# A change to a kernel

A Trainium2 kernel in raw Bass. Each change is traced through the code before it is run; then its result is given, and at the end why.

## The inputs

The reference program's inputs, by name, type and shape:

~~~text
L0_attn_x: float32 [4, 1024, 128]
L0_attn_conv_w: float32 [3, 128]
L0_attn_W_bc: float32 [128, 32]
L0_attn_b_bc: float32 [32]
L0_attn_W_dt: float32 [128, 8]
L0_attn_b_dt: float32 [8]
L0_attn_W_dtp: float32 [8, 128]
L0_attn_b_dtp: float32 [128]
L0_attn_A_log: float32 [128, 16]
L0_attn_Dcoeff: float32 [128]
L0_ffn_w_gate: float32 [352, 128]
L0_ffn_w_up: float32 [352, 128]
L0_ffn_w_down: float32 [128, 352]
~~~

## The kernel

This version passes the check below. Parts that the changes do not touch are left out, as marked.

~~~python
import concourse.bass as bass
from concourse import mybir
from contextlib import ExitStack
fp32 = mybir.dt.float32
bf16 = mybir.dt.bfloat16
u16 = mybir.dt.uint16
ALU = mybir.AluOpType
ACT = mybir.ActivationFunctionType
AX = mybir.AxisListType
BATCH, LENGTH, D = 4, 1024, 128
N = 16
RANK = 8
# ... lines 13 to 16 left out
STATES = 4
E = 128 // STATES
QUADS = D // E
SETS = N // STATES
GROUPS = SETS * QUADS
# ... lines 22 to 41 left out
AT = {
    "pe x": 0, "pe conv": (1, 2), "pe z": 4, "pe B": (11, 15, 3, 7), "pe C": (7, 8, 9, 10),
    "pe sum": (7, 11, 15, 2), "pe r": 2, "pe xq": 13, "pe tiles": 14, "pe hq": 2, "pe down": (5, 6),
    "act x": 1, "act tanh": 3, "act dt": 5, "act C": (8, 9, 10, 11),
# ... lines 46 to 56 left out
PREP_MM, PREP_EVAC = 3 + SETS, 1 + SETS
# ... lines 58 to 61 left out
class Unit:
# ... lines 63 to 68 left out
    def beyond(self, n):
        return self.first >= n
# ... lines 71 to 74 left out
def later(s, a, k, ahead, p):
    k += ahead
    unit, k, p = (s, k, p) if k < GROUPS else (a, k - GROUPS, 1 - p)
    return (unit, k, p) if unit is not None else None
class Order:
# ... lines 80 to 83 left out
    def mark(self, instruction):
        self.n += 1
        return instruction.then_inc(self.semaphore, 1)
    def need(self, n=None):
        self.engine.wait_ge(self.semaphore, self.u.at(self.per_unit, self.n if n is None else n))
def over(t, n):
    return t.rearrange("p (a t) -> p a t", a=1).broadcast_to([t.shape[0], n, t.shape[1]])
def build(nc, x, conv_w, w_bc, b_bc, w_dt, b_dt, w_dtp, b_dtp, a_log, dcoeff, w_gate, w_up, w_down, out):
# ... lines 92 to 95 left out
    with ctx:
# ... lines 97 to 101 left out
        def sem(name):
            return ctx.enter_context(nc.semaphore(name))
# ... lines 104 to 106 left out
        wbc_rep = sb("wbc_rep", [128, 2, SETS, 128])
        bbc_rep = sb("bbc_rep", [128, 2, SETS])
# ... lines 109 to 116 left out
        aneg = sb("aneg", [128, QUADS, SETS])
# ... lines 118 to 120 left out
        tap_diag = sb("tap_diag", [128, 3, 128])
# ... lines 122 to 136 left out
        c_rep = [sb(f"c_rep{h}", [128, SETS, UNIT]) for h in range(2)]
# ... lines 138 to 164 left out
                         [sb(f"{name}_norm", [128, width]), sb(f"{name}_magic", [128, lines * ROW * BLOCK], bf16)])
        qx = quant_buffers("qx", TILES * D)
        qh = quant_buffers("qh", TILES * INNER)
        x_square = sb("x_square", [128, TILES * D // BLOCK + 1, BLOCK + 2], bf16)
        def flat(t):
            return t.rearrange("p q d -> p (q d)")
        wraw, wquant = flat(hidden[:])[:, 0:WCOLS], flat(hq[:])[:, 0:WCOLS]
        spare = flat(states[0][:])
        in_use = 3 * TILES * INNER + TILES * 3 * 128
        tail_blocks = spare[:, in_use:in_use + TILES * 3 * INNER // BLOCK]\
            .rearrange("p (q n b) -> p q n b", q=TILES, n=3)
        tail_norm, tail_magic, tail_hq = (
            spare[:, i * TILES * INNER:(i + 1) * TILES * INNER].rearrange("p (q d) -> p q d", q=TILES) for i in range(3))
        tail_hq_t = spare[:, 3 * TILES * INNER:3 * TILES * INNER + TILES * 3 * 128]\
            .rearrange("p (q t) -> p q t", q=TILES)
        tail_q = [Quant([tail_blocks[:, i, n, :] for n in range(3)],
                        [tail_norm[:, i], tail_magic[:, i, 0:INNER // 2].bitcast(bf16)])
                  for i in range(TILES)]
        ps_decay = [pb(f"ps_decay{j}", [128, UNIT]) for j in range(DECAYS)]
        ps_b = pb("ps_b", [128, UNIT])
        ps_y = pb("ps_y", [128, UNIT])
        ps_prep = pb("ps_prep", [128, UNIT])
        ps_f1 = pb("ps_f1", [128, 512])
        ps_f2 = pb("ps_f2", [128, 512])
        last_gate = (ps_f1, ps_decay[0], ps_b, ps_f1)
        last_up = (ps_f2, ps_decay[2], ps_y, ps_f2)
        last_turn = (ps_decay[1], ps_decay[0], ps_decay[1], ps_decay[0])
        last_down = (ps_decay[2], ps_b, ps_y, ps_f1)
        taps_in = sem("taps_in")
        z_in = sem("z_in")
        vec_in = sem("vec_in")
        alog_in = sem("alog_in")
# ... lines 197 to 202 stand in the diff
        db_half = sem("db_half")
        w_magic_done = sem("w_magic_done")
        w_code_order = sem("w_code_order")
        selectors = sem("selectors")
        z_weights = sem("z_weights")
        z_ready = sem("z_ready")
        scan_ready = sem("scan_ready")
        setup_order = sem("setup_order")
        wq_ready = sem("wq_ready")
        wt_ready = sem("wt_ready")
        wt_taken = sem("wt_taken")
        x_in = [sem(f"x_in{h}") for h in range(2)]
        halo_in = [sem(f"halo_in{h}") for h in range(2)]
        prep_mm = sem("prep_mm")
        prep_evac = sem("prep_evac")
        tanh_done = sem("tanh_done")
        u_done = sem("u_done")
        dt_out = sem("dt_out")
        dt_done = sem("dt_done")
        dtx_done = sem("dtx_done")
        dt_in = [sem(f"dt_in{c}") for c in range(QUADS)]
        b_mm = sem("b_mm")
        decay_done = sem("decay_done")
        db_done = sem("db_done")
        scan_done = sem("scan_done")
        product_done = sem("product_done")
        sum_done = sem("sum_done")
        res_done = sem("res_done")
        gate_order = sem("gate_order")
        gate_mm = sem("gate_mm")
        up_mm = sem("up_mm")
        var_done = [sem(f"var_done{n}") for n in range(2)]
# ... lines 235 to 280 left out
        def _(sp):
            def load(a, o):
                unit = a.at(1)
                if a.beyond(2):
# ... lines 285 to 287 left out
            def load_halo(a, o):
                row = a.at(UNIT, -1 if o else UNIT)
                if a.beyond(2):
                    sp.wait_ge(sum_done, a.at(SETS, 1 - 2 * SETS))
# ... lines 292 to 327 left out
            def step(a, s, f, g, h, p):
                if a is not None:
                    if a.beyond(2):
# ... lines 331 to 333 left out
                if h is not None:
# ... lines 335 to 343 left out
        def _(act):
            channels = a_log.rearrange("(c a e) k -> c a e k", c=QUADS, a=1)
            for c in range(QUADS):
                act.dma_start(alog[:, c, :], channels[c].broadcast_to([STATES, E, N])).then_inc(alog_in, 16)
            act.wait_ge(setup_order, 1)
            nc.scalar.activation(table_in[:, 0:1], x_feat[0][:, 0:1], ACT.Exp)
            def decay(s, k, p):
                m, c = k // QUADS, k % QUADS
                if m == 0:
                    act.wait_ge(dt_in[c], s.at(16 * STATES, 16 * STATES))
                if s.beyond(1) or BANK_BEFORE[k] >= 0:
                    act.wait_ge(scan_done, s.at(GROUPS, BANK_BEFORE[k] + 1))
                nc.scalar.activation(ps_decay[BANK_OF[k]][:], dt_rep[p][:, c, 0, :], ACT.Exp,
                                     scale=aneg[:, c, m:m + 1]).then_inc(decay_done, 1)
            def head(a):
                act.wait_ge(prep_mm, 1)
                nc.scalar.activation(x_feat[0][:, 1:UNIT + 1], ps_prep[:], ACT.Copy).then_inc(prep_evac, PREP_EVAC)
                act.wait_ge(conv_done, 1)
                nc.scalar.activation(tanh_c[:], conv_0, ACT.Tanh).then_inc(tanh_done, 1)
                act.wait_ge(alog_in, 16 * QUADS)
                nc.scalar.activation(aexp[:].rearrange("p c k -> p (c k)"), alog[:].rearrange("p c k -> p (c k)"),
                                     ACT.Exp).then_inc(scan_ready, 1)
                act.wait_ge(scan_ready, 1)
                for n in range(STATES):
                    rows = slice(n * E, (n + 1) * E)
                    nc.scalar.activation(aneg[rows], aexp[rows].rearrange("p c (m n) -> p n c m", n=STATES)[:, n],
                                         ACT.Copy, scale=-1.0).then_inc(scan_ready, 1)
                act.wait_ge(z_ready, 2)
                nc.scalar.activation(table_in[:, 1:2], bz[:], ACT.Softplus)
                act.wait_ge(prep_mm, PREP_MM)
                nc.scalar.activation(dtx[:, 0, :], ps_prep[:], ACT.Softplus, bias=bz[:]).then_inc(dt_out, 1)
                act.wait_ge(dtx_done, 1)
# ... lines 376 to 387 stand in the diff
                                     bias=bbc_rep[:, 1, m:m + 1]).then_inc(head_c_done, 1)
            def setup_weights(slot):
                if slot == 7:
                    act.wait_ge(wt_ready, 1)
                    nc.scalar.activation(gate_t[:], ps_f1[:, 0:INNER], ACT.Copy, scale=CODE_SCALE).then_inc(wt_taken, 1)
                    act.wait_ge(wt_ready, 2)
                    nc.scalar.activation(up_t[:], ps_f2[:, 0:INNER], ACT.Copy, scale=CODE_SCALE).then_inc(wt_taken, 1)
                if slot == 10:
                    act.wait_ge(wt_ready, 3)
                    for j, (_, rows) in enumerate(CHUNKS):
                        nc.scalar.activation(down_t[0:rows, j, :], ps_f1[0:rows, j * D:(j + 1) * D], ACT.Copy,
                                             scale=CODE_SCALE / HIDDEN_SCALE).then_inc(wt_taken, 1)
            def prep(a, o, slot):
                if slot == AT["act x"]:
                    act.wait_ge(prep_mm, a.at(PREP_MM, 1))
                    if a.beyond(2):
                        act.wait_ge(sum_done, a.at(SETS, 1 - 2 * SETS))
                    nc.scalar.activation(x_feat[o][:, 1:UNIT + 1], ps_prep[:], ACT.Copy).then_inc(prep_evac, 1)
                if slot == AT["act tanh"]:
                    act.wait_ge(prep_mm, a.at(PREP_MM, 2))
                    if a.beyond(1):
                        act.wait_ge(u_done, a.at(1))
                    nc.scalar.activation(tanh_c[:], ps_prep[:], ACT.Tanh).then_inc(tanh_done, 1)
                if slot == AT["act dt"]:
                    act.wait_ge(prep_mm, a.at(PREP_MM, 3))
                    act.wait_ge(dtx_done, a.at(1))
                    for c in range(QUADS):
                        act.wait_ge(dt_in[c], a.at(16 * STATES))
                    nc.scalar.activation(dtx[:, 0, :], ps_prep[:], ACT.Softplus, bias=bz[:]).then_inc(dt_out, 1)
                    nc.scalar.activation(ps_prep[:], ps_prep[:], ACT.Softplus, bias=bz[:]).then_inc(dt_done, 1)
                if slot in AT["act C"]:
                    m = AT["act C"].index(slot)
                    act.wait_ge(prep_mm, a.at(PREP_MM, 4 + m))
                    if m == 0 and a.beyond(2):
                        act.wait_ge(product_done, a.at(PAIRS, -PAIRS))
                    nc.scalar.activation(c_rep[o][:, m, :], ps_prep[:], ACT.Identity,
                                         bias=bbc_rep[:, 1, m:m + 1]).then_inc(prep_evac, 1)
            def variance(u, n, tile):
                if u.beyond(1):
# ... lines 427 to 433 left out
            def gate(f, slot):
                if slot == AT["act r"]:
                    act.wait_ge(sum_done, f.at(SETS, SETS))
                    nc.scalar.activation(r_feat[:], ps_y[:], ACT.Copy).then_inc(res_done, 1)
                if slot == AT["act x1"]:
                    act.wait_ge(rstd_done[0], f.at(1, 1))
                    if f.beyond(X1):
# ... lines 441 to 448 left out
                if 0 <= slot - AT["act tiles"] < TILES:
                    i = slot - AT["act tiles"]
                    act.wait_ge(gate_mm, f.at(2 + TILES, 3 + i))
                    if f.beyond(1) or i >= 2:
# ... lines 453 to 455 left out
            def square_x(f):
                act.wait_ge(x_norm_done, f.at(1, 1))
                if f.beyond(1):
                    act.wait_ge(x_magic_done, f.at(1))
                nc.scalar.activation(x_square[:, 0:TILES * D // BLOCK, 0:BLOCK], blocked(qx.norm[:]), ACT.Square,
                                     scale=SQUARE_SCALE).then_inc(x_square_done, 1)
            def square_h(g):
                act.wait_ge(h_norm_done, g.at(1, 1))
                nc.scalar.activation(qh.magic[:], qh.norm[:], ACT.Square, scale=SQUARE_SCALE).then_inc(h_square_done, 1)
            def down(h, o, slot, bank):
                for j in range(len(CHUNKS)):
                    if slot == AT["act hq"] + j:
                        rows = CHUNKS[j][1]
                        act.wait_ge(down_mm, h.at(4, 1 + j))
                        nc.scalar.activation(hq_t[0:rows, j, :], bank[0:rows, :], ACT.Copy).then_inc(hq_evac, 1)
                if slot == AT["act variance"]:
                    act.wait_ge(down_mm, h.at(4, 4))
                    variance(h, 1, lambda i: bank[:, i * D:(i + 1) * D])
                if slot == AT["act y"]:
                    normalised(h, o, lambda i: bank[:, i * D:(i + 1) * D])
            def normalised(h, o, tile, n=1, uses=0):
                act.wait_ge(rstd_done[n], h.at(1, 1 + uses))
                if h.beyond(2):
                    act.wait_ge(stored[o], h.nth(16))
                for i in range(TILES):
                    last = nc.scalar.activation(
                        y_out[o][:, i * D:(i + 1) * D], tile(i), ACT.Copy, scale=norm_bufs[n][2][:, i:i + 1])
                last.then_inc(y_done, 1)
            def step(a, s, f, g, h, p):
                for k in range(GROUPS):
                    at = later(s, a, k, AHEAD, p)
                    if at:
# ... lines 488 to 495 stand in the diff
                    if g is not None:
                        gate(g, k + GROUPS)
                    if a is not None and k == AT["act tanh"]:
                        prep(a, 1 - p, k)
                    if f is not None and k == AT["act r variance"]:
                        act.wait_ge(gate_mm, f.at(2 + TILES, 1))
                        variance(f, 0, r_tile)
                    if f is not None and k == AT["act x square"]:
                        square_x(f)
                    if g is not None and k == AT["act h square"]:
# ... lines 506 to 512 stand in the diff
            def tail(f, g, h, p):
                def r_of_last(i):
                    return ps_decay[0][:, i * D:(i + 1) * D]
                def tanh(i):
                    act.wait_ge(last_gate_mm, i + 1)
                    if i < 2:
                        act.wait_ge(silu_done, f.at(TILES, i - 1))
                    else:
                        act.wait_ge(last_silu, i - 1)
                    nc.scalar.activation(gate_tanh[:, i % 2, :], last_gate[i][:, 0:INNER], ACT.Tanh,
                                         scale=0.5).then_inc(last_tanh, 1)
                def square(i):
                    if i < TILES - 1:
                        act.wait_ge(last_norm, i + 1)
                    else:
                        act.wait_ge(end_norm, 1)
                    nc.scalar.activation(tail_q[i].magic, tail_q[i].norm, ACT.Square,
                                         scale=SQUARE_SCALE).then_inc(last_square, 1)
                def evacuate(i):
                    act.wait_ge(last_turned, i + 1)
                    rows = CHUNKS[2][1]
                    nc.scalar.activation(tail_hq_t[:, i, 0:256], last_turn[i][:, 0:256], ACT.Copy).then_inc(last_evac, 1)
                    nc.scalar.activation(tail_hq_t[0:rows, i, 256:384], last_turn[i][0:rows, 256:384],
                                         ACT.Copy).then_inc(last_evac, 1)
                down(h, p, AT["act hq"] + 2, ps_prep)
                gate(f, AT["act r"])
                gate(g, AT["act tiles"] + 2)
                act.wait_ge(last_r_mm, 1)
                variance(f, 0, r_of_last)
                gate(g, AT["act tiles"] + 3)
                act.wait_ge(rstd_done[0], f.at(1, 1))
                act.wait_ge(down_mm, f.at(4, 4 - 4 * X1))
# ... lines 545 to 554 left out
                tanh(0)
                tanh(1)
                tanh(2)
                square(0)
                tanh(3)
# ... lines 560 to 579 left out
        def _(pool):
# ... lines 581 to 589 left out
            def times_c(s, j, p):
                pool.wait_ge(scan_done, s.at(GROUPS, 2 * j + 2))
                if j % SET_PAIRS == 0 and not s.beyond(1):
# ... lines 593 to 595 left out
                if j % SET_PAIRS == 0 and (s.beyond(1) or j >= PRODUCTS):
                    pool.wait_ge(sum_done, s.at(SETS, (j - PRODUCTS) // SET_PAIRS + 1))
# ... lines 598 to 600 left out
            def norm(u, n):
# ... lines 602 to 604 left out
                orders[n].mark(nc.gpsimd.tensor_tensor(var_eps[:], var[:], eps[:], ALU.add))
                orders[n].need()
                nc.gpsimd.tensor_tensor(rstd[:], var_eps[:], power[:], ALU.pow).then_inc(rstd_done[n], 1)
            def code_sum(order, u, b, width, magic_done):
                order.unit(u)
                pool.wait_ge(magic_done, u.at(1, 1))
                order.mark(nc.gpsimd.tensor_tensor(b.norm[:, 0:width], b.norm[:, 0:width], b.magic[:, 0:width], ALU.add))
            def code_sub(order, b, width):
                order.need()
                order.mark(nc.gpsimd.tensor_tensor(b.norm[:, 0:width], b.norm[:, 0:width], b.magic[:, 0:width],
                                                   ALU.subtract))
            def gate(f, slot):
# ... lines 617 to 622 left out
                if slot == AT["pool xq"]:
# ... lines 624 to 626 left out
                    if f.beyond(1):
# ... lines 628 to 630 left out
            def quant(g, slot, coded=0):
# ... lines 632 to 639 left out
                if slot == AT["pool hq"]:
# ... lines 641 to 644 left out
                    if g.beyond(1):
# ... lines 646 to 648 left out
            def step(a, s, f, g, h, p):
                for k in range(GROUPS):
                    if s is not None and k % 2 and (a is not None or k < GROUPS - 1):
                        times_c(s, k // 2, p)
                    if a is None and k == LAST_HQ:
                        quant(g, AT["pool hq"], 1)
                    elif g is not None and (a is not None or k < LAST_HQ):
                        quant(g, k)
                    if h is not None:
                        quant(h, k + GROUPS)
                    if f is not None:
                        gate(f, k)
                    if h is not None and k == AT["pool norm"]:
# ... lines 662 to 699 left out
        def _(dve):
            setup = Order(dve, setup_order, 0)
# ... lines 702 to 705 left out
            setup.unit(Unit(0))
            setup.mark(nc.vector.memset(x_feat[0][:, 0:1], 0.0))
            setup.mark(nc.vector.memset(x_feat[1][:, UNIT + 1:UNIT + 2], 0.0))
            setup.mark(nc.vector.memset(wraw[96:128, 2 * D:3 * D], 0.0))
            setup.mark(nc.vector.memset(wraw[96:128, 5 * D:6 * D], 0.0))
            setup.mark(nc.vector.memset(qx.amax[:], 1.0))
            setup.mark(nc.vector.memset(x_square[:, TILES * D // BLOCK, :], 0.0))
# ... lines 713 to 737 left out
            for n in range(STATES):
                rows = slice(n * E, (n + 1) * E)
                setup.mark(nc.vector.tensor_copy(bbc_rep[rows].rearrange("p k m -> p (k m)"),
# ... lines 741 to 745 left out
            setup.mark(nc.vector.tensor_scalar(dskip1[:], dskip[:], 1.0, None, ALU.add))
            setup.need()
            nc.vector.tensor_scalar(skip_diag[:], ident[:], dskip1[:], None, ALU.mult).then_inc(selectors, 1)
# ... lines 749 to 752 left out
            def quant_op(n, src, dst, b, width, twice=1.0):
                blocks = width // BLOCK
                wide = b is qx or b is qh and width == TILES * INNER
                amax = b.amax[:].rearrange("p a r -> p (a r)") if b is qh else b.amax
                magic, norm = b.magic[:, 0:width], b.norm[:, 0:width]
                if n == 0 and wide:
                    return rows_of_amax(b, src, slice(0, blocks // ROW))
                if n == 0:
                    return nc.vector.tensor_reduce(out=amax[:, 0:blocks], in_=blocked(src), axis=AX.X,
                                                   op=ALU.max, apply_absolute_value=True)
                if n == 1 and wide:
                    return nc.vector.tensor_scalar(b.scale[:].rearrange("p (a r) -> p a r", r=ROW), b.amax[:, :, 0:ROW],
                                                   1.0 / (6.0 * TIE_DOWN), 1e-12 * twice, ALU.mult, ALU.max)
                if n == 1:
                    return nc.vector.tensor_scalar(b.scale[:, 0:blocks], amax[:, 0:blocks], 1.0 / (6.0 * TIE_DOWN),
                                                   1e-12 * twice, ALU.mult, ALU.max)
                if n == 2:
                    return nc.vector.reciprocal(b.inv[:, 0:blocks], b.scale[:, 0:blocks])
                if n == 3:
                    return nc.vector.tensor_tensor(blocked(norm), blocked(src), spread_out(b.inv[:, 0:blocks]),
                                                   ALU.mult)
                if n == 4:
                    high = norm.bitcast(u16).rearrange("p (w two) -> p w two", two=2)[:, :, 1]
                    return nc.vector.tensor_scalar(magic.bitcast(u16), high, EXPONENT, None, ALU.bitwise_and)
                if n == 5:
                    return nc.vector.tensor_scalar(magic, magic, 1.0, MAGIC, ALU.max, ALU.mult)
                if n == 9:
                    square, to = (x_square[:, :, 0:BLOCK], blocked(b.magic[:, 0:width + BLOCK])) if b is qx \
                        else (b.magic[:], b.magic[:])
                    return nc.vector.tensor_scalar(to, square, MAGIC_LOW, MAGIC_HIGH, ALU.add, ALU.min)
                if n == 6:
                    return nc.vector.tensor_tensor(norm, norm, magic, ALU.add)
                if n == 7:
                    return nc.vector.tensor_tensor(norm, norm, magic, ALU.subtract)
                return nc.vector.tensor_tensor(blocked(dst), blocked(norm), spread_out(b.scale[:, 0:blocks]),
                                               ALU.mult)
            def head():
                dve.wait_ge(dt_out, 1)
# ... lines 791 to 797 stand in the diff
                    last = quant_op(n, wraw, wquant, qh, WCOLS)
                    if n < 5:
                        setup.mark(last)
                    else:
                        last.then_inc(w_magic_done, 1)
            def half_times_b(part):
                cs = slice(2 * part, 2 * part + 2)
                dve.wait_ge(b_mm, 1)
                for c in range(QUADS)[cs]:
                    dve.wait_ge(dt_in[c], 16 * STATES)
                nc.vector.scalar_tensor_tensor(
                    out=db[0][:, cs], in0=over(ps_b[:], 2), scalar=bbc_rep[:, 0, 0:1], in1=dt_rep[0][:, cs, 1, :],
                    op0=ALU.add, op1=ALU.mult).then_inc(db_done if part else db_half, 1)
            def times_b(s, m, p):
                dve.wait_ge(b_mm, s.at(SETS, m + 1))
                if m == 0:
                    for c in range(QUADS):
                        dve.wait_ge(dt_in[c], s.at(16 * STATES, 16 * STATES))
                if s.beyond(1) or m >= DB:
                    dve.wait_ge(scan_done, s.at(GROUPS, QUADS * (m - DB + 1)))
                nc.vector.scalar_tensor_tensor(
                    out=db[m % DB][:], in0=over(ps_b[:], QUADS), scalar=bbc_rep[:, 0, m:m + 1], in1=dt_rep[p][:, :, 1, :],
                    op0=ALU.add, op1=ALU.mult).then_inc(db_done, 1)
            def scan(s, k, p):
                ring = states[p].shape[1]
                if p == 1 and k >= ring:
                    dve.wait_ge(product_done, s.at(PAIRS, (k - ring) // 2 + 1))
                elif s.beyond(2):
                    dve.wait_ge(product_done, s.at(PAIRS, (k - ring - GROUPS) // 2 + 1))
                dve.wait_ge(decay_done, s.at(GROUPS, k + 1))
                if k < 2 and not s.beyond(1):
                    dve.wait_ge(db_half, 1)
                else:
                    dve.wait_ge(db_done, s.at(SETS, k // QUADS + 1))
# ... lines 832 to 836 left out
            def prep(a, o, slot):
                if slot == AT["dve dtx"]:
                    dve.wait_ge(dt_done, a.at(1))
                    for c in range(QUADS):
                        dve.wait_ge(dt_in[c], a.at(16 * STATES))
                    nc.vector.tensor_tensor(dtx[:, 1, :], ps_prep[:], x_feat[o][:, 1:UNIT + 1],
                                            ALU.mult).then_inc(dtx_done, 1)
            def u_of(a, o):
                dve.wait_ge(tanh_done, a.at(1, 1))
                if a.beyond(2):
                    dve.wait_ge(b_mm, a.at(SETS, -SETS))
# ... lines 848 to 850 left out
            def gate(f, slot, early):
                src = flat(x1[f.first % X1][:])
                for n in [n for n, place in AT["dve x quant"].items() if place == (slot, early)]:
                    if n == 0:
                        order_g.unit(f)
                        dve.wait_ge(x1_done, f.at(1, 1))
                        if f.beyond(1):
                            dve.wait_ge(xq_done, f.at(1))
                    elif n == 5:
                        dve.wait_ge(x_square_done, f.at(1, 1))
                        if f.beyond(1):
# ... lines 862 to 870 left out
                    else:
                        order_g.mark(last)
                if 0 <= slot - AT["dve tiles"] < TILES and not early:
                    i = slot - AT["dve tiles"]
                    if i == 0 and f.beyond(1):
# ... lines 876 to 884 left out
            def quant(g, slot, early, coded=False):
                for n in [n for n, place in AT["dve h quant"].items() if place == (slot, early)]:
                    if n == 0:
                        order_q.unit(g)
                        dve.wait_ge(hidden_done, g.at(TILES, TILES))
                        if g.beyond(1):
# ... lines 891 to 898 left out
                    elif n == 5:
                        last.then_inc(h_magic_done, 1)
                        assert order_q.n == DVE_QUANT, order_q.n
                        if coded:
                            dve.wait_ge(h_magic_done, g.at(1, 1))
                            codes.mark(quant_op(6, None, None, qh, TILES * INNER))
                            codes.need()
                            quant_op(7, None, None, qh, TILES * INNER).then_inc(h_code_done, 1)
                    else:
                        order_q.mark(last)
            def step(a, s, f, g, h, p):
                for k in range(GROUPS):
                    at = later(s, a, k, LEAD, p) if (k + LEAD) % QUADS == 0 else None
                    if k == 2 and not s.beyond(1):
# ... lines 913 to 915 left out
                    if k == 4 and not s.beyond(1):
                        times_b(s, 1, p)
                    if k == AT["dve u"] and a is not None:
                        u_of(a, 1 - p)
                    for early in (True, False):
                        if not early and s is not None:
                            scan(s, k, p)
                        if g is not None:
                            gate(g, k + GROUPS, early)
                            quant(g, k, early, a is None)
                        if f is not None:
                            gate(f, k, early)
                    if a is not None:
                        prep(a, 1 - p, k)
            def tail(f, g, h, p):
                def last_product():
# ... lines 932 to 934 left out
                    dve.wait_ge(sum_done, f.at(SETS, (j - PRODUCTS) // SET_PAIRS + 1))
# ... lines 936 to 938 left out
                def amax_of_hidden():
# ... lines 940 to 946 left out
                    order_q.mark(rows_of_amax(qh, src, slice(most, TILES * INNER // BLOCK // ROW)))
                def x_of_last():
# ... lines 949 to 952 left out
                    order_g.mark(quant_op(0, src, None, qx, TILES * D))
                    order_g.need()
                    order_g.mark(quant_op(1, src, None, qx, TILES * D))
# ... lines 956 to 963 left out
                    codes.mark(quant_op(6, src, None, qx, TILES * D))
                    codes.need()
                    codes.mark(quant_op(7, src, None, qx, TILES * D))
# ... lines 967 to 969 left out
                def hidden_of_last(i):
# ... lines 971 to 981 left out
                    codes.mark(quant_op(0, hidden[:, i, :], None, tail_q[i], INNER, HIDDEN_SCALE))
                    codes.need()
                    codes.mark(quant_op(1, None, None, tail_q[i], INNER, HIDDEN_SCALE))
                    codes.need()
                    quant_op(2, None, None, tail_q[i], INNER, HIDDEN_SCALE).then_inc(last_inv, 1)
                def code(i):
                    dve.wait_ge(last_square, i + 1)
                    codes.mark(quant_op(9, None, None, tail_q[i], INNER, HIDDEN_SCALE))
# ... lines 990 to 997 left out
                order_q.mark(quant_op(1, None, None, qh, TILES * INNER, HIDDEN_SCALE))
# ... lines 999 to 1002 left out
                hidden_of_last(0)
                hidden_of_last(1)
                code(0)
                hidden_of_last(2)
                code(1)
                hidden_of_last(3)
                end = TILES - 1
                dve.wait_ge(last_inv, end + 1)
                quant_op(3, hidden[:, end, :], None, tail_q[end], INNER).then_inc(end_norm, 1)
                code(2)
                code(3)
                dve.wait_ge(last_sum, end + 1)
                codes.mark(quant_op(7, None, None, tail_q[end], INNER, HIDDEN_SCALE))
                codes.need()
                quant_op(8, None, tail_hq[:, end], tail_q[end], INNER).then_inc(end_hq, 1)
            head()
            half_times_b(0)
            run(step, tail)
        @block.tensor
        def _(pe):
            pe.wait_ge(masks, 2)
            def head(a):
                pe.wait_ge(x_in[0], 16)
                for i in range(TILES):
                    last = nc.tensor.transpose(ps_prep[:, i * 128:(i + 1) * 128], x_tok[0][:, i, :], ident[:])
                last.then_inc(prep_mm, 1)
                pe.wait_ge(z_in, 16 * 4)
                nc.tensor.matmul(ps_f1[:, 0:D], wdt_t, wdtp, start=True, stop=True)
                nc.tensor.matmul(ps_f1[:, D:D + 1], wdtp, bdt[:], start=True, stop=True).then_inc(z_weights, 1)
                pe.wait_ge(prep_evac, PREP_EVAC)
                pe.wait_ge(z_ready, 2)
                pe.wait_ge(u_done, 1)
# ... lines 1035 to 1041 stand in the diff
                nc.tensor.matmul(ps_y[:], wbc_rep[:, 1, m], u_feat[0][:], start=True, stop=True).then_inc(head_c, 1)
            def setup_weights(slot):
                if slot == 6:
                    pe.wait_ge(wq_ready, 1)
                    pe.wait_ge(z_ready, 2)
                    for i, bank in enumerate((ps_f1, ps_f2)):
                        for j, (start, rows) in enumerate(CHUNKS):
                            last = nc.tensor.transpose(bank[:, start:start + rows],
                                                       wquant[0:rows, (i * 3 + j) * D:(i * 3 + j + 1) * D],
                                                       ident[0:rows, 0:rows])
                        last.then_inc(wt_ready, 1)
                if slot == 9:
                    pe.wait_ge(wt_taken, 1)
                    for j, (start, rows) in enumerate(CHUNKS):
                        last = nc.tensor.matmul(ps_f1[0:rows, j * D:(j + 1) * D],
                                                wquant[:, 6 * D + start:6 * D + start + rows], center[:],
                                                start=True, stop=True)
                    last.then_inc(wt_ready, 1)
            def sum_states(s, m, p):
                if m == 0 and s.beyond(1):
                    pe.wait_ge(res_done, s.at(1))
                elif m == 0:
                    pe.wait_ge(head_c_done, SETS)
                pe.wait_ge(product_done, s.at(PAIRS, (m + 1) * SET_PAIRS))
                if m == 0:
                    for c in range(QUADS):
                        nc.tensor.matmul(ps_y[c * E:(c + 1) * E, :], skip_diag[:, c * E:(c + 1) * E],
                                         x_feat[p][:, 1:UNIT + 1], start=True, stop=False)
                for c in range(QUADS):
                    last = nc.tensor.matmul(ps_y[c * E:(c + 1) * E, :], gather[:],
                                            product[:, (m * SET_PAIRS + c // 2) % PRODUCTS, c % 2, :],
                                            start=False, stop=(m == SETS - 1))
                last.then_inc(sum_done, 1)
            def prep(a, o, slot):
                if slot == AT["pe x"]:
                    pe.wait_ge(x_in[o], a.nth(16, 16))
                    pe.wait_ge(prep_evac, a.at(PREP_EVAC))
                    if not a.beyond(2):
                        pe.wait_ge(dt_out, 1)
                    for i in range(TILES):
                        last = nc.tensor.transpose(ps_prep[:, i * 128:(i + 1) * 128], x_tok[o][:, i, :], ident[:])
                    last.then_inc(prep_mm, 1)
# ... lines 1084 to 1089 stand in the diff
                        last = nc.tensor.matmul(ps_prep[:], tap_diag[:, tap], x_feat[o][:, tap:tap + UNIT],
                                                start=(tap == 0), stop=(tap == 2))
                    if tap == 2:
                        last.then_inc(prep_mm, 1)
                if slot == AT["pe z"]:
                    pe.wait_ge(u_done, a.at(1, 1))
                    nc.tensor.matmul(ps_prep[:], wz[:], u_feat[o][:], start=True, stop=True).then_inc(prep_mm, 1)
                if slot in AT["pe C"]:
                    m = AT["pe C"].index(slot)
                    if m == 0:
                        pe.wait_ge(dtx_done, a.at(1, 1))
                    else:
                        pe.wait_ge(prep_evac, a.at(PREP_EVAC, 1 + m))
                    nc.tensor.matmul(ps_prep[:], wbc_rep[:, 1, m], u_feat[o][:], start=True, stop=True)\
                      .then_inc(prep_mm, 1)
            def spread_b(u, m, o):
                if u.beyond(1) or m:
                    pe.wait_ge(db_done, u.at(SETS, m))
                nc.tensor.matmul(ps_b[:], wbc_rep[:, 0, m], u_feat[o][:], start=True, stop=True).then_inc(b_mm, 1)
            def gate(f, slot):
                if slot == AT["pe r"]:
                    pe.wait_ge(res_done, f.at(1, 1))
                    if f.beyond(1):
                        pe.wait_ge(silu_done, f.at(TILES))
                    else:
                        pe.wait_ge(wt_taken, 5)
                    for i in range(TILES):
                        last = nc.tensor.matmul(ps_f1[:, i * D:(i + 1) * D], r_feat[:, i * 128:(i + 1) * 128],
                                                center[:], start=True, stop=True)
                    last.then_inc(gate_mm, 1)
                if slot == AT["pe xq"]:
                    pe.wait_ge(x1_done, f.at(1, 1))
# ... lines 1122 to 1125 left out
                if 0 <= slot - AT["pe tiles"] < TILES:
# ... lines 1127 to 1135 left out
                    elif f.beyond(2):
                        pe.wait_ge(y_done, f.at(1, -1))
                    elif f.beyond(1):
                        pe.wait_ge(hidden_done, f.at(TILES))
                    nc.tensor.matmul(ps_f2[:, 0:INNER], xq_t[:, i * 128:(i + 1) * 128], up_t[:],
                                     start=True, stop=True).then_inc(up_mm, 1)
            def project(bank, columns, x1_tile, hq_chunk):
                nc.tensor.matmul(bank[:, columns], ident[:], x1_tile, start=True, stop=False)
                for j, (_, rows) in enumerate(CHUNKS):
                    last = nc.tensor.matmul(bank[:, columns], hq_chunk(j, rows), down_t[0:rows, j, :],
                                            start=False, stop=(j == 2))
                return last
            def down(h, slot, bank, bank_free=None):
                for j, (start, rows) in enumerate(CHUNKS):
                    if slot == AT["pe hq"] + j:
                        if j == 0:
                            pe.wait_ge(hq_done, h.at(1, 1))
                            if bank_free is not None:
                                pe.wait_ge(*bank_free)
                        else:
                            pe.wait_ge(hq_evac, h.at(3, j))
                        for i in range(TILES):
                            last = nc.tensor.transpose(bank[0:rows, i * 128:(i + 1) * 128],
                                                       hq[:, i, start:start + rows], ident[:])
                        last.then_inc(down_mm, 1)
                if slot in AT["pe down"]:
                    n = AT["pe down"].index(slot)
                    each = TILES // len(AT["pe down"])
                    if n == 0:
                        pe.wait_ge(hq_evac, h.at(3, 3))
                    for i in range(n * each, (n + 1) * each):
                        last = project(bank, slice(i * D, (i + 1) * D), x1[h.first % X1][:, i, :],
                                       lambda j, rows: hq_t[0:rows, j, i * 128:(i + 1) * 128])
                    if i == TILES - 1:
# ... lines 1170 to 1178 stand in the diff
                            spread_b(a, m, 1 - p)
                        if slot == k and m >= 2 and s is not None:
                            spread_b(s, m, p)
                    for m, slot in enumerate(AT["pe sum"]):
                        if slot == k and m < SETS - 1 and s is not None:
                            sum_states(s, m, p)
                        if slot == k and m == SETS - 1 and f is not None:
                            sum_states(f, m, 1 - p)
                    if s is not None and not s.beyond(1):
                        setup_weights(k)
                    if a is not None and k == AT["pe conv"][-1]:
                        prep(a, 1 - p, k)
                    if g is not None:
                        gate(g, k + GROUPS)
                    if f is not None:
                        gate(f, k)
                    if h is not None:
                        down(h, k, ps_f2, (hidden_done, g.at(TILES, TILES)))
                    if a is not None and k != AT["pe conv"][-1]:
                        prep(a, 1 - p, k)
                    elif k >= LAST_TURN:
                        down(g, k - LAST_TURN + AT["pe hq"], ps_prep, (prep_evac, UNITS * PREP_EVAC))
            def tail(f, g, h, p):
                def r_of_last():
                    pe.wait_ge(res_done, f.at(1, 1))
                    pe.wait_ge(scan_done, UNITS * GROUPS)
                    for i in range(TILES):
                        last = nc.tensor.matmul(ps_decay[0][:, i * D:(i + 1) * D], r_feat[:, i * 128:(i + 1) * 128],
                                                center[:], start=True, stop=True)
                    last.then_inc(last_r_mm, 1)
                def x_of_last():
                    pe.wait_ge(x1_done, f.at(1, 1))
# ... lines 1211 to 1214 left out
                def gate_of_last(i):
                    gate_free, up_free = (((silu_done, f.at(TILES)), (hidden_done, f.at(TILES))),
                                          ((x1_done, f.at(1, 1)), (scan_done, UNITS * GROUPS)),
                                          ((db_done, UNITS * SETS), (res_done, f.at(1, 1))),
# ... lines 1219 to 1244 left out
                sum_states(f, SETS - 1, p)
# ... lines 1246 to 1285 left out
~~~

## The check

Each version is built for the chip and then run in the instruction-level simulator with its race detector on. The run must end, and the outputs must be finite and agree with the reference within bounds. A version can fail by a data race, a semaphore race, a deadlock, NaN or inf, wrong values, a read of memory that it has not written, or a refusal by the build. The simulator fills memory that was never written with NaN and refuses most reads of bytes that still belong to an earlier tile. The race detector takes semaphore waits and drains, with what follows from them, as order. Queue order serves between TensorE's matmuls and transposes, except in the row-tile case below; on another engine it does not order a compute instruction's write after an earlier compute instruction's read, whatever the distance. It also counts as data races, when nothing orders them, two engines on one PSUM bank and 32-partition quadrant, reads included; two matmuls from different row tiles of one tiling mode into one bank and quadrant; and two Pool instructions in which different Q7 cores both read or both write the same 16 partitions, the cores being counted from each operand's start partition. A wait on an engine's compute instruction covers its earlier compute instructions. Most reads of SBUF or PSUM bytes last written under another tensor's name are refused, padding included.

## Change 1, to the kernel above

~~~diff
--- before.py
+++ after.py
@@ -197,6 +197,7 @@
         w_in = sem("w_in")
         masks = sem("masks")
         conv_order = sem("conv_order")
+        tap_diag_done = sem("tap_diag_done")
         conv_done = sem("conv_done")
         head_c = sem("head_c")
         head_c_done = sem("head_c_done")
@@ -376,12 +377,14 @@
                 act.wait_ge(dt_out, 1)
                 for n in range(STATES):
                     act.dma_start(dt_rep[0][n * E:(n + 1) * E, 1], dtx[E:2 * E]).then_inc(dt_in[1], 16)
+                act.wait_ge(selectors, 1)
+                c_of_first(0)
                 nc.scalar.activation(table_in[:, 2:3], bz[:], ACT.Exp)
                 act.wait_ge(scan_ready, 1 + STATES)
-                act.wait_ge(selectors, 1)
+                c_of_first(1)
                 for k in range(AHEAD):
                     decay(a, k, 0)
-                c_of_first(0)
+                c_of_first(2)
             def c_of_first(m):
                 act.wait_ge(head_c, m + 1)
                 nc.scalar.activation(c_rep[0][:, m, :], ps_y[:], ACT.Identity,
@@ -488,8 +491,9 @@
                         decay(*at)
                     if s is not None:
                         if not s.beyond(1):
-                            if k < SETS - 1:
-                                c_of_first(k + 1)
+                            if k == 0:
+                                c_of_first(3)
+                                prep(a, 1 - p, AT["act x"])
                             setup_weights(k)
                     if f is not None:
                         gate(f, k)
@@ -506,7 +510,7 @@
                         square_h(g)
                     if h is not None:
                         down(h, 1 - p, k, ps_f2)
-                    if a is not None and k != AT["act tanh"]:
+                    if a is not None and k != AT["act tanh"] and (a.beyond(2) or k != AT["act x"]):
                         prep(a, 1 - p, k)
                     elif k > LAST_TURN:
                         down(g, p, k - LAST_TURN - 1 + AT["act hq"], ps_prep)
@@ -791,7 +795,7 @@
                 nc.vector.tensor_tensor(dtx[:, 1, :], dtx[:, 0, :], x_feat[0][:, 1:UNIT + 1], ALU.mult).then_inc(dtx_done, 1)
                 for i in range(3):
                     last = nc.vector.tensor_scalar(tap_diag[:, i], ident[:], half_taps[:, i:i + 1], None, ALU.mult)
-                setup.mark(last)
+                last.then_inc(tap_diag_done, 1)
                 dve.wait_ge(w_in, 16 * 5)
                 for n in range(6):
                     setup.need()
@@ -1035,7 +1039,8 @@
                 nc.tensor.matmul(ps_prep[:], wz[:], u_feat[0][:], start=True, stop=True).then_inc(prep_mm, PREP_MM - 1)
                 pe.wait_ge(selectors, 1)
                 spread_b(a, 0, 0)
-                c_of_first(0)
+                for m in range(3):
+                    c_of_first(m)
             def c_of_first(m):
                 if m:
                     pe.wait_ge(head_c_done, m)
@@ -1084,6 +1089,7 @@
                 if slot in AT["pe conv"]:
                     i = AT["pe conv"].index(slot)
                     if i == 0:
+                        pe.wait_ge(tap_diag_done, 1)
                         pe.wait_ge(prep_evac, a.at(PREP_EVAC, 1))
                         pe.wait_ge(halo_in[o], a.nth(16, 16))
                     for tap in ((0, 1, 2)[i:] if len(AT["pe conv"]) == i + 1 else (i,)):
@@ -1170,9 +1176,9 @@
                         last.then_inc(down_mm, 1)
             def step(a, s, f, g, h, p):
                 for k in range(GROUPS):
-                    if not s.beyond(1) and k < SETS - 1:
-                        c_of_first(k + 1)
-                    if not s.beyond(1) and k == 3:
+                    if not s.beyond(1) and k == 1:
+                        c_of_first(3)
+                    if not s.beyond(1) and k == 2:
                         spread_b(s, 1, p)
                     for m, slot in enumerate(AT["pe B"]):
                         if slot == k and m < 2 and a is not None:
~~~

### Trace

1. Hunks in order.
 - A new semaphore `tap_diag_done`.
 - ACT head: `selectors` wait and `c_of_first(0)` move ahead of the Exp table touch, `c_of_first(1)` goes before the first decays, `c_of_first(2)` after them. Touches `ps_y`, `c_rep[0]`, `head_c`, `head_c_done`.
 - ACT step: only `c_of_first(3)` remains, at k = 0, followed by the x evacuation of unit 1 (`ps_prep` to `x_feat[1]`, `prep_evac`).
 - ACT step: `prep` at slot "act x" is skipped for unit 1.
 - DVE head: the last `tap_diag` write increments `tap_diag_done`, not `setup_order`.
 - PE head: `c_of_first` 0, 1, 2 in a row.
 - PE conv: a wait on `tap_diag_done`.
 - PE step: `c_of_first(3)` at k = 1, `spread_b(s, 1, p)` at k = 2 rather than 3 (`ps_b`, `b_mm`).

2. Count of the C handshake. SETS = 16/4 = 4. PE issues m = 0, 1, 2 in head and 3 in step, so `head_c` reaches 4. ACT issues 0, 1, 2 in head and 3 at k = 0, so `head_c_done` reaches 4. `sum_states` m = 0 waits `head_c_done, SETS`, which is 4. No call is lost or doubled.

3. Is `ps_y` shared safely? PE m = 1 runs `pe.wait_ge(head_c_done, m)` with 1, so it overwrites after ACT read m = 0; the same holds for 2 and 3. ACT waits `head_c, m + 1` before each read. PE and ACT therefore alternate strictly on that bank, and the skip matmul of `sum_states` comes only after the fourth read.

4. Can the moved `selectors` wait hang ACT? Just before the dt_rep DMAs ACT has `act.wait_ge(dtx_done, 1)`. DVE increments `dtx_done` in `head()`, which follows the setup with `skip_diag ... .then_inc(selectors, 1)`. So `selectors` is at least 1 by then. For `bbc_rep`, the copies are marked on `setup_order` and `setup.need()` stands before the `skip_diag` instruction, so the wait also covers the bias read. The replicas in `wbc_rep` have their writer left out; PE still waits `selectors` before its first use, and the C matmul of m = 1 also follows ACT's `dtx_done` through `head_c_done`.

5. Head liveness. PE's `spread_b(a, 0, 0)` has no db wait for m = 0 of unit 0. C of 0 needs no ACT. ACT evacuates 0, PE issues 1; ACT touches the Exp table, waits `scan_ready` for its own `aneg` writes, evacuates 1; PE issues 2 and leaves head. ACT runs the AHEAD decays, whose `aneg` wait still precedes them, then evacuates 2. Do those decays depend on something PE now holds back? They need `dt_in` and perhaps earlier scans; the first two scans need `db_half`, hence `b_mm` 1, which PE made before any C. No cycle.

6. Step k = 0 and 1. PREP_MM = 7, PREP_EVAC = 5. PE k = 0, slot "pe x": waits `prep_evac` 5, given whole by the ACT head, and `dt_out` 1; then `prep_mm` becomes 8. PE k = 1: `c_of_first(3)` waits `head_c_done` 3, from the ACT head. ACT k = 0: `decay`, then `head_c` 4 from PE k = 1, then act x waits `a.at(PREP_MM, 1)` = 8, already issued in PE k = 0. It sets `prep_evac` to 6, which PE's first conv tap needs later in k = 1. PE's C of 3 comes before that tap in the loop body, so ACT and PE do not block each other.

7. Is act x done once per unit? With s unit 0, a is unit 1, `a.beyond(2)` false, so the slot 1 call is skipped and the k = 0 call replaces it. From unit 2 the condition is true and the normal slot serves. A skipped call at k = 1 falls to `elif k > LAST_TURN`. The tail's `AT["act hq"] + 2` leaves two turns for ACT's last slots, which puts LAST_TURN at 13; k = 1 does not enter.

8. The early x evacuation writes `x_feat[1][:, 1:UNIT + 1]`; the setup memset touches column UNIT + 1 only. `ps_prep` is written by the transposes after `dt_out`, read after `prep_mm` 8, rewritten after `prep_evac` 6. Ordered at both ends.

9. `tap_diag`. Three DVE writes, the increment on the last; a wait on it covers the earlier two by the check's rule. That matches the Trainium skill's PSUM page, which has a semaphore increment sit on the producing instruction. PE waits 1 before tap 0, and taps 1 and 2 follow on PE. DVE reaches these writes right after `dtx_done`, before its `w_in` wait, so no cycle arises. One increment only, so no ambiguous wait.

10. The removed `setup.mark(last)`: does `setup.need()` now expect a value never reached? `Order.n` grows only in `mark`, and `need` uses that n, so the first `need` in the weight loop waits for the previous mark, already met. Its operands are `wraw` and `qh` buffers, none of them `tap_diag`. The printed foreign wait on `setup_order` is for 1. Others, if any, are left out.

11. `spread_b(s, 1)` at k = 2. It waits `db_done` 1, incremented by `half_times_b` of part 1, the DVE's second read of `ps_b`; the first half is earlier on DVE and covered. The call site of part 1 falls in omitted lines under `if k == 2`. The wait now precedes conv taps 1 and 2, so could DVE need the tanh first? Tanh is ACT k = 3, behind `decay(3 + AHEAD)`, which needs later scans; a `u_of` before DVE's k = 2 branch would already have hung. DVE's scans 0 and 1 need only the decays from ACT's early work and `db_half`. `times_b(s, 1)` at DVE k = 4 then waits `b_mm` 2, which comes earlier than before. `b_mm` order stays 0, 1, then 2 at slot 3.

12. `c_rep[0]` is written by ACT and read by Pool's `times_c`, whose first-unit wait is partly left out; the counter `head_c_done` still counts m upwards, and its values arrive no later relative to a need that ACT has. No result of Pool's `times_c` is required for ACT's m = 3.

13. Weighing: the riskiest new access is PE's conv reading `tap_diag` once its ordering left `setup_order`; `pe.wait_ge(tap_diag_done, 1)` closes it. The next is the three-way interleave of ACT, PE and DVE at k = 0 to 2, which steps 5, 6 and 11 find acyclic. Remaining risk lies in omitted lines, such as an absolute wait on `setup_order`. The forecast is that the version passes.

Verdict before the run: it passes the check (chance of passing: 86 in 100).

### Result

The version passed the check. It also gave the right result on a Trainium2 chip.

## Why change 1 passed

A near version failed with a data race:

~~~text
RaceCondition: Single-core race (core 0)
READ(tap_diag) without proper synchronization with prior op WRITE(tap_diag) which is DVE instruction #25, but this READ is only synchronized with DVE instructions through #24.
Prior Instruction I-1574 : DVE TensorScalarPtr out=[dt.float32@tap_diag_set:[[384, 128], [1, 128]]] in=[dt.float32@ident_set:[[128, 128], [1, 128]], dt.float32@half_taps_set:[[3, 128], [1, 1]]] op0=AluOpType.mult reverse0=False op1=AluOpType.bypass reverse1=False apply_transpose=False is_tensor_scalar_addr=False is_scalar_tensor_tensor=False is_tensor_tensor_scan=False negate_second_output=False 
[cut]
~~~

From that version to this one:

~~~diff
--- before.py
+++ after.py
@@ -198,4 +198,5 @@
         masks = sem("masks")
         conv_order = sem("conv_order")
+        tap_diag_done = sem("tap_diag_done")
         conv_done = sem("conv_done")
         head_c = sem("head_c")
@@ -795,5 +796,5 @@
                 for i in range(3):
                     last = nc.vector.tensor_scalar(tap_diag[:, i], ident[:], half_taps[:, i:i + 1], None, ALU.mult)
-                setup.mark(last)
+                last.then_inc(tap_diag_done, 1)
                 dve.wait_ge(w_in, 16 * 5)
                 for n in range(6):
@@ -1089,4 +1090,5 @@
                     i = AT["pe conv"].index(slot)
                     if i == 0:
+                        pe.wait_ge(tap_diag_done, 1)
                         pe.wait_ge(prep_evac, a.at(PREP_EVAC, 1))
                         pe.wait_ge(halo_in[o], a.nth(16, 16))
~~~

The place that could most easily break is PE's first conv for unit 1, which reads `tap_diag[:, tap]` as the matmul's stationary operand. DVE writes those three slices in `head()`, right after the multiply that raises `dtx_done`.

`pe.wait_ge(tap_diag_done, 1)` keeps it right. `last.then_inc(tap_diag_done, 1)` sits on the third write, and by the check's rule that wait covers the two before it.

The near version marked the third write on `setup_order` instead. The printed PE lines do not wait on that semaphore. Its message says the READ of `tap_diag` was synchronized only through DVE instruction #24, while the write it names is #25. #24 is likely the `dtx` multiply, reached through ACT's `dtx_done` wait, which would make #25 the first of the three `tap_diag` writes, not the marked one; the message names neither #24 nor the reader.

The kernel before the change also used `setup.mark(last)`. There ACT evacuated x at k = 1, after `decay` for group 1 + AHEAD. That decay's `scan_done` wait likely carried the order to PE through `prep_evac`. With the evacuation moved to k = 0, that cover is likely gone. `BANK_BEFORE` and `AHEAD` are not printed.

The deciding rule comes from the check and the message: a read of what another engine wrote needs order after the write itself, by semaphore waits or drains and what follows from them.

The trace in hindsight. The forecast was right. Step 9 decided it: the increment is on the last of three writes and PE waits before tap 0; step 13 named this as the riskiest access. It did not find the old order that had covered the read.

Step 13 is wrong in one phrase, "once its ordering left `setup_order`": the near version kept the mark on `setup_order` and still raced, and no printed PE line waits on that semaphore, so the mark did not order the read. Recounted: `prep_mm` 7 then 8, `prep_evac` 5 then 6, `head_c` and `head_c_done` 4, and LAST_TURN 13 from slots k = 14 and 15.

Step 10's "already met" and its account of `Order` rest on left-out lines. Step 11's "would already have hung" and "needs later scans" rest on unprinted `AHEAD`, `BANK_BEFORE` and slot values. Step 12 rests partly on Pool's omitted wait. The pass settles the doubts about a hang at k = 0 to 2 and about an unseen `setup_order` wait.

To carry over. When a change moves an evacuation earlier on one engine, check whether another engine's read of a third engine's constants was ordered only through the waits that used to precede that evacuation, and whether a direct semaphore now covers the last write.
